# A change to a kernel

A Trainium2 kernel in Tile for eight cores. Each change is traced through the code before it is run; then its result is given, and at the end why.

## The inputs

From the reference program:

~~~python
kernel_name = 'mk_adj_ffn_d1_adj_r2_12a894'
_drawn_inputs = setup_float32
def setup_float32(seed: int=0):
    np.random.seed(seed)
    _w = jnp.asarray
    def _rec_inputs():
        import jax
        import jax.numpy as jnp
        _gk = jax.random.key(0)
        x = -0.0005207 + 1.001 * jax.random.normal(jax.random.fold_in(_gk, 1), (4096, 128), jnp.float32)
        _a = jax.random.bernoulli(jax.random.fold_in(_gk, 2), 0.00195312, (4096, 4096))
        _af = _a.astype(jnp.float32)
        adj = _af
        return (x, adj)
    x, adj = _rec_inputs()
    def _L0_gnn_setup():
        import jax, jax.numpy as jnp
        import numpy as np
        N, M, D = (4096, 4096, 128)
        GAMMA = 0.1
        NEG = -9000000000000000.0
        XAVIER_GAIN = 1.414
        key = jax.random.key(0)
        k1, k2, k3, k4, k5 = jax.random.split(key, 5)
        input1 = jax.random.normal(k1, (N, D), dtype=jnp.float32)
        input2 = jax.random.normal(k2, (M, D), dtype=jnp.float32)
        adj = (jax.random.uniform(k3, (N, M)) < 0.004).astype(jnp.float32)
        std = XAVIER_GAIN * float(np.sqrt(2.0 / (D + 1)))
        a1 = jax.random.normal(k4, (D, 1), dtype=jnp.float32) * std
        a2 = jax.random.normal(k5, (D, 1), dtype=jnp.float32) * std
        return {'input1': input1, 'input2': input2, 'adj': adj, 'a1': a1, 'a2': a2}
    _L0_gnn_all = _L0_gnn_setup()
    _L0_gnn_in = {k: v for k, v in _L0_gnn_all.items() if k in ('input2', 'a1', 'a2')}
    del _L0_gnn_all
    def _L0_ffn_setup():
        import jax, jax.numpy as jnp
        import numpy as np
        IN_CH = 128
        OUT_CH = 128
        key = jax.random.key(0)
        kx, kw, kb = jax.random.split(key, 3)
        x = jax.random.normal(kx, (8, 2048, IN_CH), dtype=jnp.float32)
        bound = 1.0 / np.sqrt(IN_CH)
        weight = jax.random.uniform(kw, (OUT_CH, IN_CH), dtype=jnp.float32, minval=-bound, maxval=bound)
        bias = jax.random.uniform(kb, (OUT_CH,), dtype=jnp.float32, minval=-bound, maxval=bound)
        return {'x': x, 'weight': weight, 'bias': bias}
    _L0_ffn_all = _L0_ffn_setup()
    _L0_ffn_in = {k: v for k, v in _L0_ffn_all.items() if k in ('weight', 'bias')}
    del _L0_ffn_all
    return {'x': x, 'adj': adj, 'L0_gnn_input2': _L0_gnn_in['input2'], 'L0_gnn_a1': _L0_gnn_in['a1'], 'L0_gnn_a2': _L0_gnn_in['a2'], 'L0_ffn_weight': _L0_ffn_in['weight'], 'L0_ffn_bias': _L0_ffn_in['bias']}
def setup_float32(seed=0):
    import zlib
    import numpy as np
    out = dict(_drawn_inputs(seed))
    spreads = {}
    factors = {'L0_ffn_bias': 3.466}
    for name, (base, spread) in spreads.items():
        noise = np.random.default_rng([zlib.crc32(name.encode()), seed]).standard_normal(out[name].shape)
        drawn = base * np.exp(spread * noise) if base else spread * noise
        out[name] = jnp.asarray(drawn.astype(out[name].dtype))
    for name, factor in factors.items():
        out[name] = (out[name] * factor).astype(out[name].dtype)
    return out
def setup_inputs():
    return {k: jnp.asarray(v).astype(jnp.bfloat16) for k, v in setup_float32(0).items()}
~~~

## The kernel

This version passes the check below.

~~~python
import math
import concourse.bass as bass
import concourse.tile as tile
from concourse import mybir
from concourse.masks import make_identity
BF = mybir.dt.bfloat16
F32 = mybir.dt.float32
I32 = mybir.dt.int32
ALU = mybir.AluOpType
ACT = mybir.ActivationFunctionType
AX = mybir.AxisListType
ET = mybir.EngineType
PSUM = bass.MemoryType.PSUM
N_IT = 4
N_JT = 32
LOG_SCALE = 72.0 * math.log(2.0)
LN_EPS = 1e-5
T_LIMIT = 20.0
RHO_LIMIT = 2.0 ** 25
NEG_BIG = -3.0e38
DEN_TINY = 2.0 ** -110
SETS = (range(0, 7), range(7, 12), range(12, 17), range(17, 22), range(22, 27), range(27, 32))
D1, P, A, D2, D3, D4 = SETS
CUT = 12
def input_shard_spec():
    return {
        "x": (("core_a", "core_b", "hbm"), None),
        "adj": (("core_a", "core_b", "hbm"), None),
    }
def kernel(tc, ins, outs):
    nc = tc.nc
    x, adj, vin = ins["x"], ins["adj"], ins["L0_gnn_input2"]
    a1, a2, wf, bias = ins["L0_gnn_a1"], ins["L0_gnn_a2"], ins["L0_ffn_weight"], ins["L0_ffn_bias"]
    out = outs[0]
    with (
        tc.tile_pool(name="const", bufs=1) as cp,
        tc.tile_pool(name="big", bufs=1) as bp,
        tc.tile_pool(name="work", bufs=2) as wp,
        tc.tile_pool(name="dram", bufs=1, space=bass.MemoryType.DRAM) as dp,
        tc.tile_pool(name="tp", bufs=2, space=PSUM) as tpp,
        tc.tile_pool(name="acc", bufs=1, space=PSUM) as accp,
        tc.tile_pool(name="misc", bufs=1, space=PSUM) as mp,
        tc.manual_schedule(engines={ET.PE, ET.DVE, ET.Activation, ET.SP, ET.Pool}),
    ):
        nc.scalar.preload_act_table_set("natural_log_exp_and_others")
        xs = cp.tile([128, N_IT, 128], BF, name="xs")
        nc.sync.dma_start(out=xs[:], in_=x[:, :].rearrange("(t p) d -> p t d", p=128))
        a1s = cp.tile([128, 1], BF, name="a1s")
        a2s = cp.tile([128, 1], BF, name="a2s")
        nc.scalar.dma_start(out=a1s[:], in_=a1[:, :])
        nc.scalar.dma_start(out=a2s[:], in_=a2[:, :])
        ws = cp.tile([128, 128], BF, name="ws")
        nc.scalar.dma_start(out=ws[:], in_=wf[:, :])
        bs = cp.tile([1, 128], BF, name="bs")
        nc.scalar.dma_start(out=bs[:], in_=bias[:].rearrange("(a d) -> a d", a=1))
        vT = [bp.tile([128, 1, 2048], BF, name=f"vT{h}") for h in range(2)]
        for h in range(2):
            nc.sync.dma_start_transpose(out=vT[h][:], in_=vin[h * 2048:(h + 1) * 2048, :])
        PIECES = {it: (((0, N_JT),) if it == 2 else ((0, CUT), (CUT, N_JT))) for it in range(N_IT)}
        aTt = {}
        for it in range(N_IT):
            for lo, hi in PIECES[it]:
                aTt[it, lo] = bp.tile([128, hi - lo, 128], BF, name=f"aT{it}_{lo}")
                nc.sync.dma_start_transpose(out=aTt[it, lo][:], in_=adj[it * 128:(it + 1) * 128, lo * 128:hi * 128])
        def aT(it, lo, hi):
            for a, b in PIECES[it]:
                if a <= lo and hi <= b:
                    return aTt[it, a][:, lo - a:hi - a, :]
        warm = cp.tile([128, 128], BF, name="warm")
        nc.vector.memset(warm[:], 1.0)
        ones = cp.tile([128, 512], BF, name="ones")
        nc.vector.memset(ones[:], 1.0)
        nls = cp.tile([128, 1], F32, name="nls")
        nc.vector.memset(nls[:], -LOG_SCALE)
        epsc = cp.tile([128, 1], F32, name="epsc")
        nc.vector.memset(epsc[:], LN_EPS)
        tiny = cp.tile([128, 1], F32, name="tiny")
        nc.vector.memset(tiny[:], 1e-30)
        tinyd = cp.tile([128, 1], F32, name="tinyd")
        nc.vector.memset(tinyd[:], DEN_TINY * 2.0 ** 40)
        ident = cp.tile([128, 128], BF, name="ident")
        make_identity(nc, ident[:])
        identf = cp.tile([128, 128], F32, name="identf")
        make_identity(nc, identf[:])
        va = []
        for g in range(4):
            vg = bp.tile([128, 8, 130], BF, name=f"va{g}")
            nc.gpsimd.memset(vg[:, :, 128:130], 1.0)
            va.append(vg)
        wm = accp.tile([128, 512], F32, name="wm", tag="acc2")
        for _ in range(42):
            nc.tensor.matmul(wm[:, 0:128], lhsT=warm[:], rhs=warm[:], start=True, stop=True)
        ea = cp.tile([128, N_JT], F32, name="ea")
        eb = cp.tile([128, N_JT], F32, name="eb")
        t_all = cp.tile([128, N_JT], F32, name="t_all")
        t2 = cp.tile([128, N_JT], F32, name="t2")
        tps = mp.tile([128, N_JT], F32, name="tps", tag="m")
        tvs, accs = {}, {}
        def v_cols(jt):
            return vT[jt // 16][:, 0, (jt % 16) * 128:(jt % 16) * 128 + 128]
        def v_dot(g):
            for jt in range(g * 8, g * 8 + 8):
                nc.tensor.matmul(tps[:, jt:jt + 1], lhsT=v_cols(jt), rhs=a2s[:],
                                 start=(jt == 0), stop=(jt % 8 == 7), skip_group_check=True)
        def v_back(g):
            tvs[g] = tpp.tile([128, 1024], BF, name="tv", tag="tp")
            for b in range(8):
                nc.tensor.transpose(tvs[g][:, b * 128:(b + 1) * 128], v_cols(g * 8 + b), ident[:])
        def v_aug(g):
            nc.scalar.activation(va[g][:, :, 0:128], tvs[g][:].rearrange("p (b d) -> p b d", b=8), ACT.Copy)
        def v_exp(h):
            hs = slice(h * 16, (h + 1) * 16)
            nc.scalar.activation(ea[:, hs], tps[:, hs], ACT.Exp, bias=nls[:])
            nc.scalar.activation(eb[:, hs], tps[:, hs], ACT.Exp, bias=nls[:], scale=0.2)
        def product(it, jts, lhs, reg, first, last):
            if it not in accs:
                accs[it] = accp.tile([128, 512], F32, name=f"acc{it}", tag=f"acc{it}")
            for jt in jts:
                nc.tensor.matmul(accs[it][:, reg * 256:reg * 256 + 129], lhsT=lhs(jt),
                                 rhs=va[jt // 8][:, jt % 8, 0:129],
                                 start=(first and jt == 0), stop=(last and jt == N_JT - 1), skip_group_check=True)
        LO, HI = range(0, CUT), range(CUT, N_JT)
        def agg(it, jts=range(N_JT)):
            product(it, jts, lambda jt: aT(it, jt, jt + 1)[:, 0, :], 0, True, True)
        a1r = cp.tile([128, 128], BF, name="a1r")
        a1f = cp.tile([128, 1], F32, name="a1f")
        st = cp.tile([128, N_IT, 6], F32, name="st")
        mv = cp.tile([128, N_IT, 2], F32, name="mv")
        rs = cp.tile([128, N_IT], F32, name="rs")
        xn = cp.tile([128, N_IT, 128], BF, name="xn")
        xT = cp.tile([128, 512], BF, name="xT")
        rho = cp.tile([128, 512], BF, name="rho")
        chk = cp.tile([128, 2], F32, name="chk")
        xmb = cp.tile([128, N_IT, 128], F32, name="xmb")
        x0 = cp.tile([128, N_IT, 128], F32, name="x0")
        us = [bp.tile([128, len(r), 512], BF, name=f"u{r[0]}") for r in SETS]
        def u(jt):
            for r, t in zip(SETS, us):
                if jt in r:
                    return t[:, jt - r[0], :]
        def upper(eng, jts):
            for jt in jts:
                eng.tensor_scalar(out=u(jt), in0=rho[:], scalar1=ea[:, jt:jt + 1], scalar2=eb[:, jt:jt + 1],
                                  op0=ALU.mult, op1=ALU.max)
        def upper_act(jts):
            lrs = [wp.tile([128, 512], F32, name="lr", bufs=4) for _ in jts]
            for jt, lr in zip(jts, lrs):
                nc.scalar.activation(lr[:], sp[:], ACT.Relu, bias=t_all[:, jt:jt + 1])
            for jt, lr in zip(jts, lrs):
                nc.scalar.activation(u(jt), lr[:], ACT.Exp, scale=0.8, bias=t2[:, jt:jt + 1])
        for t in range(N_IT):
            nc.vector.bn_stats(out=st[:, t, :], in_=xs[:, t, :])
        for t in range(N_IT):
            nc.vector.bn_aggr(out=mv[:, t, :], in_=st[:, t, :])
        nc.scalar.activation(rs[:], mv[:, :, 1], ACT.Ln, bias=epsc[:])
        nc.scalar.activation(rs[:], rs[:], ACT.Exp, scale=-0.5)
        wst = cp.tile([128, 1], F32, name="wst")
        wc = cp.tile([128, 128], BF, name="wc")
        nc.scalar.activation(wc[:], ws[:], ACT.Copy, scale=1.0 / 128.0, accum_out=wst[:])
        nc.gpsimd.tensor_scalar(out=wc[:], in0=ws[:], scalar1=wst[:], scalar2=None, op0=ALU.subtract)
        nc.vector.tensor_copy(out=a1f[:], in_=a1s[:])
        nc.vector.tensor_scalar(out=a1r[:], in0=ones[:, 0:128], scalar1=a1f[:], scalar2=None, op0=ALU.mult)
        for t in range(N_IT):
            nc.vector.tensor_scalar(out=xn[:, t, :], in0=xs[:, t, :], scalar1=mv[:, t, 0:1], scalar2=rs[:, t:t + 1],
                                    op0=ALU.subtract, op1=ALU.mult)
        def center(its):
            for it in its:
                nc.vector.tensor_scalar(out=x0[:, it, :], in0=xs[:, it, :], scalar1=mv[:, it, 0:1], scalar2=None,
                                        op0=ALU.subtract)
        misc = accp.tile([128, 512], F32, name="misc", tag="acc3")
        bb = cp.tile([128, 128], F32, name="bb")
        wT = cp.tile([128, 128], BF, name="wT")
        nc.tensor.matmul(misc[:, 128:256], lhsT=ones[0:1, 0:128], rhs=bs[:], start=True, stop=True)
        v_back(0)
        tx = tpp.tile([128, 1024], BF, name="tx", tag="tp")
        for t in range(N_IT):
            nc.tensor.transpose(tx[:, t * 128:(t + 1) * 128], xn[:, t, :], ident[:])
        nc.vector.tensor_copy(out=xT[:], in_=tx[:, 0:512])
        v_dot(0)
        v_dot(1)
        sp = mp.tile([128, 512], F32, name="sp", tag="sp")
        nc.tensor.matmul(sp[:], lhsT=a1r[:], rhs=xT[:], start=True, stop=True)
        nc.scalar.activation(bb[:], misc[:, 128:256], ACT.Copy)
        v_aug(0)
        v_exp(0)
        center(range(0, 2))
        for it in range(N_IT):
            nc.vector.tensor_scalar(out=xmb[:, it, :], in0=bb[:], scalar1=mv[:, it, 0:1], scalar2=None, op0=ALU.add)
        nc.scalar.activation(rho[:], sp[:], ACT.Exp, scale=0.8, accum_out=chk[:, 0:1])
        upper(nc.vector, range(0, 2))
        v_dot(2)
        v_dot(3)
        v_back(1)
        v_exp(1)
        nc.scalar.activation(t_all[:], tps[:], ACT.Copy)
        nc.vector.tensor_scalar(out=t2[:], in0=t_all[:], scalar1=0.2, scalar2=-LOG_SCALE, op0=ALU.mult, op1=ALU.add)
        v_aug(1)
        upper(nc.gpsimd, P)
        v_back(2)
        okc = cp.tile([128, 2], BF, name="okc")
        flag = cp.tile([1, 1], I32, name="flag")
        nc.vector.tensor_reduce(out=chk[:, 1:2], in_=t_all[:], axis=AX.X, op=ALU.max, apply_absolute_value=True)
        upper(nc.vector, range(2, 3))
        nc.vector.tensor_scalar(out=okc[:, 0:1], in0=chk[:, 1:2], scalar1=T_LIMIT, scalar2=None, op0=ALU.is_le)
        nc.vector.scalar_tensor_tensor(out=okc[:, 1:2], in0=chk[:, 0:1], scalar=RHO_LIMIT, in1=okc[:, 0:1],
                                       op0=ALU.is_le, op1=ALU.mult)
        nc.tensor.matmul(misc[0:1, 0:1], lhsT=okc[:, 1:2], rhs=ones[:, 0:1], start=True, stop=True)
        upper(nc.vector, range(3, 4))
        nc.vector.tensor_scalar(out=flag[:], in0=misc[0:1, 0:1], scalar1=127.5, scalar2=None, op0=ALU.is_lt)
        upper(nc.vector, D1[4:])
        v_back(3)
        agg(0, LO)
        tw = tpp.tile([128, 1024], BF, name="tw", tag="tp")
        nc.tensor.transpose(tw[:, 0:128], wc[:], ident[:])
        v_aug(2)
        v_aug(3)
        upper_act(A[:2])
        nc.scalar.activation(wT[:], tw[:, 0:128], ACT.Copy)
        upper_act(A[2:])
        unsafe = nc.values_load(flag[0:1, 0:1], engines=[ET.DVE, ET.SP, ET.Activation], min_val=0, max_val=1)
        with tc.If(unsafe > 0):
            t_dram = dp.tile([4096], F32, name="t_dram")
            m_dram = dp.tile([512], F32, name="m_dram")
            with tc.tile_pool(name="slow", bufs=1) as fp:
                nc.sync.dma_start(out=t_dram[:].rearrange("(c p) -> p c", p=128), in_=t_all[:])
                s_bc = fp.tile([128, 512], F32, name="s_bc")
                nc.scalar.activation(s_bc[:], sp[:], ACT.Copy)
                t_bc = fp.tile([128, 1024], F32, name="t_bc")
                rows = fp.tile([128, 1024], BF, name="rows")
                pen = fp.tile([128, 1024], F32, name="pen")
                mt = fp.tile([128, N_IT, 4], F32, name="mt")
                for g in range(4):
                    gs = slice(g * 1024, (g + 1) * 1024)
                    nc.sync.dma_start(out=t_bc[:], in_=t_dram[gs].rearrange("(a n) -> a n", a=1).broadcast_to([128, 1024]))
                    for it in range(N_IT):
                        nc.sync.dma_start(out=rows[:], in_=adj[it * 128:(it + 1) * 128, gs])
                        nc.vector.tensor_scalar(out=pen[:], in0=rows[:], scalar1=0.0, scalar2=NEG_BIG,
                                                op0=ALU.is_le, op1=ALU.mult)
                        nc.vector.tensor_tensor(out=pen[:], in0=pen[:], in1=t_bc[:], op=ALU.add)
                        nc.vector.tensor_reduce(out=mt[:, it, g:g + 1], in_=pen[:], axis=AX.X, op=ALU.max)
                mt2 = fp.tile([128, N_IT], F32, name="mt2")
                nc.vector.tensor_reduce(out=mt2[:], in_=mt[:], axis=AX.X, op=ALU.max)
                nc.sync.dma_start(out=m_dram[:].rearrange("(t p) -> p t", p=128), in_=mt2[:])
                m = fp.tile([128, 512], F32, name="m")
                nc.sync.dma_start(out=m[:], in_=m_dram[:].rearrange("(a n) -> a n", a=1).broadcast_to([128, 512]))
                nc.vector.tensor_tensor(out=m[:], in0=m[:], in1=s_bc[:], op=ALU.add)
                nc.vector.scalar_tensor_tensor(out=m[:], in0=m[:], scalar=0.2, in1=m[:], op0=ALU.mult, op1=ALU.max)
                for jt in range(N_JT):
                    z = fp.tile([128, 512], F32, name="z")
                    nc.vector.tensor_scalar(out=z[:], in0=s_bc[:], scalar1=t_all[:, jt:jt + 1], scalar2=None, op0=ALU.add)
                    nc.vector.scalar_tensor_tensor(out=z[:], in0=z[:], scalar=0.2, in1=z[:], op0=ALU.mult, op1=ALU.max)
                    nc.vector.tensor_tensor(out=z[:], in0=z[:], in1=m[:], op=ALU.subtract)
                    nc.vector.tensor_scalar(out=z[:], in0=z[:], scalar1=0.0, scalar2=-200.0, op0=ALU.min, op1=ALU.max)
                    nc.scalar.activation(z[:], z[:], ACT.Exp, bias=nls[:])
                    nc.vector.tensor_copy(out=u(jt), in_=z[:])
        ys, qs = {}, {}
        def epi_y(it):
            qs[it] = wp.tile([128, 2], F32, name="q", bufs=4)
            ys[it] = wp.tile([128, 128], F32, name="y", bufs=4)
            nc.scalar.activation(ys[it][:], accs[it][:, 0:128], ACT.Copy, scale=0.9)
            last = it == N_IT - 1
            nc.scalar.activation(qs[it][:, 0:1], accs[it][:, 128:129], ACT.Ln, scale=0.1 * (1.0 if last else 2.0 ** 40),
                                 bias=tiny[:])
            if last:
                nc.scalar.activation(qs[it][:, 0:1], qs[it][:, 0:1], ACT.Exp, scale=-1.0)
            nc.gpsimd.tensor_tensor(out=ys[it][:], in0=ys[it][:], in1=x0[:, it, :], op=ALU.add)
        mine = bp.tile([128, N_IT, 128], BF, name="mine")
        every = bp.tile([128, N_IT, 1024], BF, name="every")
        w = [bp.tile([128, N_JT, 128], BF, name=f"w{it}") for it in range(N_IT)]
        def weights(it, lo, hi):
            for r, t in zip(SETS, us):
                if lo in r:
                    nc.vector.tensor_tensor(out=w[it][:, lo:hi, :], in0=aT(it, lo, hi),
                                            in1=t[:, lo - r[0]:hi - r[0], it * 128:(it + 1) * 128], op=ALU.min)
        def att(it, jts):
            product(it, jts, lambda jt: w[it][:, jt, :], 1, False, True)
        N_ALT = 2
        zs, rss, svs, zTs = {}, {}, {}, {}
        incs = []
        def epi_c(it):
            q, den = qs[it], accs[it][:, 384:385]
            if it < N_IT - 1:
                nc.scalar.activation(q[:, 1:2], den, ACT.Ln, bias=tinyd[:], scale=2.0 ** 40)
                nc.scalar.activation(q[:, 1:2], q[:, 1:2], ACT.Exp, scale=-1.0, bias=q[:, 0:1])
            else:
                nc.vector.tensor_scalar(out=q[:, 1:2], in0=den, scalar1=DEN_TINY, scalar2=q[:, 0:1],
                                        op0=ALU.max, op1=ALU.mult)
                nc.vector.reciprocal(out=q[:, 1:2], in_=q[:, 1:2])
        def epi_z(it):
            z = zs[it] = wp.tile([128, 128], F32, name="z", bufs=4)
            if it < N_ALT:
                cn = wp.tile([128, 128], F32, name="cn")
                nc.scalar.activation(cn[:], accs[it][:, 256:384], ACT.Copy, scale=qs[it][:, 1:2])
                nc.gpsimd.tensor_tensor(out=z[:], in0=cn[:], in1=ys[it][:], op=ALU.add)
            else:
                nc.vector.scalar_tensor_tensor(out=z[:], in0=accs[it][:, 256:384], scalar=qs[it][:, 1:2],
                                               in1=ys[it][:], op0=ALU.mult, op1=ALU.add)
            nc.gpsimd.tensor_tensor(out=xmb[:, it, :], in0=z[:], in1=xmb[:, it, :], op=ALU.add)
        def epi_bn(it):
            svs[it] = wp.tile([128, 8], F32, name="sv", bufs=4)
            nc.vector.bn_stats(out=svs[it][:, 0:6], in_=zs[it][:])
        def epi_ag(it):
            nc.vector.bn_aggr(out=svs[it][:, 6:8], in_=svs[it][:, 0:6])
        def epi_t(it):
            t = tpp.tile([128, 512], F32, name="zT", tag="tp")
            nc.tensor.transpose(t[:, 0:128], zs[it][:], identf[:])
            zTs[it] = wp.tile([128, 128], BF, name="zTs", bufs=4)
            nc.scalar.activation(zTs[it][:], t[:, 0:128], ACT.Copy)
        def epi_r(it):
            r = rss[it] = wp.tile([128, 1], F32, name="rr", bufs=4)
            nc.scalar.activation(r[:], svs[it][:, 7:8], ACT.Ln, bias=epsc[:])
            nc.scalar.activation(r[:], r[:], ACT.Exp, scale=-0.5)
        def epi_f(it):
            nc.tensor.matmul(accs[it][:, 0:128], lhsT=zTs[it][:], rhs=wT[:], start=True, stop=True)
        def wts(it, r):
            weights(it, r[0], r[-1] + 1)
        def step(it, r):
            wts(it, r)
            att(it, r)
        def upper_safe(r):
            with tc.If(unsafe == 0):
                upper(nc.vector, r)
        step(0, D1)
        agg(0, HI)
        upper_safe(D2)
        step(0, D2)
        agg(1, LO)
        step(1, D1)
        upper_safe(D3)
        agg(1, HI)
        step(0, D3)
        step(1, D2)
        step(1, D3)
        upper_safe(D4)
        center(range(2, N_IT))
        epi_y(0)
        epi_y(1)
        step(0, A)
        step(0, P)
        step(0, D4)
        epi_c(0)
        epi_z(0)
        step(1, A)
        step(1, P)
        step(1, D4)
        epi_c(1)
        epi_z(1)
        agg(2)
        epi_y(2)
        step(2, D1)
        epi_t(0)
        epi_bn(0)
        epi_ag(0)
        epi_r(0)
        step(2, P)
        epi_f(0)
        epi_t(1)
        epi_bn(1)
        epi_ag(1)
        epi_r(1)
        step(2, A)
        epi_f(1)
        with tc.collective(replica_groups=[list(range(8))], shared_outs=[every[:]], sems=N_IT) as cc:
            def epi_o(it):
                if it < N_ALT:
                    fr = wp.tile([128, 128], F32, name="fr")
                    nc.scalar.activation(fr[:], accs[it][:, 0:128], ACT.Copy, scale=rss[it][:])
                    nc.gpsimd.tensor_tensor(out=mine[:, it, :], in0=fr[:], in1=xmb[:, it, :], op=ALU.add)
                else:
                    nc.vector.scalar_tensor_tensor(out=mine[:, it, :], in0=accs[it][:, 0:128], scalar=rss[it][:],
                                                   in1=xmb[:, it, :], op0=ALU.mult, op1=ALU.add)
                incs.append(cc.remote_dma_broadcast_einops(every[:, it], mine[:, it], remote_sem=cc.sems[it],
                                                           repeat="R (a b) f -> S (R a) (b f)", sizes={"a": 16, "b": 8}))
            epi_o(0)
            epi_o(1)
            step(2, D2)
            step(2, D3)
            step(2, D4)
            epi_c(2)
            agg(3, LO)
            step(3, D1)
            epi_z(2)
            epi_bn(2)
            epi_ag(2)
            step(3, P)
            epi_t(2)
            epi_r(2)
            agg(3, HI)
            epi_f(2)
            epi_y(3)
            step(3, A)
            step(3, D2)
            step(3, D3)
            epi_o(2)
            step(3, D4)
            epi_c(3)
            epi_z(3)
            epi_t(3)
            epi_bn(3)
            epi_ag(3)
            epi_r(3)
            epi_f(3)
            epi_o(3)
            for it in range(N_IT):
                cc.wait_inc(cc.sems[it], incs[it], acquire=[every[:, it]])
                nc.sync.dma_start(out=out[:, :].rearrange("(r t a b) d -> t r a (b d)", r=8, a=16, b=8)[it],
                                  in_=every[:, it])
~~~

## The check

Each version is built for the chip and then run in the instruction-level simulator with its race detector on. The run must end, and the outputs must be finite and agree with the reference within bounds. A version can fail by a data race, a semaphore race, a deadlock, NaN or inf, wrong values, a read of memory that it has not written, or a refusal by the build. The simulator fills memory that was never written with NaN and refuses most reads of bytes that still belong to an earlier tile. Tile gives a tile its slot at its first write; tiles of one tag take their slots in the order in which the code first writes them, while other ready work may be reordered; a deadlock over slots is found when the kernel is built.

## Change 1, to the kernel above

~~~diff
--- before.py
+++ after.py
@@ -197,6 +197,7 @@
         v_aug(1)
         upper(nc.gpsimd, P)
         v_back(2)
+        agg(0, LO)
         okc = cp.tile([128, 2], BF, name="okc")
         flag = cp.tile([1, 1], I32, name="flag")
         nc.vector.tensor_reduce(out=chk[:, 1:2], in_=t_all[:], axis=AX.X, op=ALU.max, apply_absolute_value=True)
@@ -209,7 +210,6 @@
         nc.vector.tensor_scalar(out=flag[:], in0=misc[0:1, 0:1], scalar1=127.5, scalar2=None, op0=ALU.is_lt)
         upper(nc.vector, D1[4:])
         v_back(3)
-        agg(0, LO)
         tw = tpp.tile([128, 1024], BF, name="tw", tag="tp")
         nc.tensor.transpose(tw[:, 0:128], wc[:], ident[:])
         v_aug(2)
@@ -331,34 +331,39 @@
         step(0, D3)
         step(1, D2)
         step(1, D3)
+        step(0, A)
+        step(1, A)
+        step(0, P)
+        step(1, P)
+        epi_y(0)
+        epi_y(1)
         upper_safe(D4)
         center(range(2, N_IT))
-        epi_y(0)
-        epi_y(1)
-        step(0, A)
-        step(0, P)
+        agg(2)
+        epi_y(2)
         step(0, D4)
         epi_c(0)
         epi_z(0)
-        step(1, A)
-        step(1, P)
         step(1, D4)
         epi_c(1)
         epi_z(1)
-        agg(2)
-        epi_y(2)
         step(2, D1)
-        epi_t(0)
+        step(2, P)
+        step(2, A)
+        step(2, D2)
+        step(2, D3)
+        step(2, D4)
         epi_bn(0)
         epi_ag(0)
-        epi_r(0)
-        step(2, P)
-        epi_f(0)
-        epi_t(1)
         epi_bn(1)
         epi_ag(1)
+        epi_t(0)
+        epi_r(0)
+        epi_t(1)
         epi_r(1)
-        step(2, A)
+        epi_c(2)
+        agg(3, LO)
+        epi_f(0)
         epi_f(1)
         with tc.collective(replica_groups=[list(range(8))], shared_outs=[every[:]], sems=N_IT) as cc:
             def epi_o(it):
@@ -373,26 +378,21 @@
                                                            repeat="R (a b) f -> S (R a) (b f)", sizes={"a": 16, "b": 8}))
             epi_o(0)
             epi_o(1)
-            step(2, D2)
-            step(2, D3)
-            step(2, D4)
-            epi_c(2)
-            agg(3, LO)
             step(3, D1)
+            step(3, P)
+            agg(3, HI)
             epi_z(2)
             epi_bn(2)
             epi_ag(2)
-            step(3, P)
             epi_t(2)
             epi_r(2)
-            agg(3, HI)
-            epi_f(2)
             epi_y(3)
             step(3, A)
             step(3, D2)
+            epi_f(2)
             step(3, D3)
+            step(3, D4)
             epi_o(2)
-            step(3, D4)
             epi_c(3)
             epi_z(3)
             epi_t(3)
~~~

### Trace

1. Hunks in order.
 - Hunk 1: `agg(0, LO)` is inserted after `v_back(2)`: tag acc0, `va[0]`, `va[1]`, `aT0_0`.
 - Hunk 2: its old position after `v_back(3)` is removed.
 - Hunk 3: for rows 0 and 1, `step` on A and P and `epi_y` go before `upper_safe(D4)`; `agg(2)`, `epi_y(2)` go before `step(0, D4)`; all `step(2, …)` go before `epi_t(0)`; `epi_c(2)` and `agg(3, LO)` leave the collective block. Touched, among others: acc0 to acc3, tag tp, q, y, z, zTs, rr, sv.
 - Hunk 4: inside the block, `step(3, P)` and `agg(3, HI)` go before `epi_z(2)`; `epi_f(2)` goes after `step(3, D2)`; `epi_o(2)` goes after `step(3, D4)`.

2. Are the operands of the earlier `agg(0, LO)` written? LO is jt 0..11, so `va[jt // 8]` is va[0] for 0..7 and va[1] for 8..11. `v_aug(0)` and `v_aug(1)` stand above it, and the gpsimd memset fills columns 128:130. `aT(0, 11, 12)` falls in piece (0, 12), loaded by SP. Every operand has its writer earlier in the code.

3. Can that placement close a loop over tp slots? First writes are tv0, tx, tv1, tv2, tv3, tw with two slots. tv1 and tv2 take the slots of tv0 and tx, after `v_aug(0)` and the xT copy; tv3 takes tv1's after `v_aug(1)`; tw takes tv2's after `v_aug(2)`. PE now waits for `v_aug(1)` in the aggregation; that needs only `v_back(1)`, earlier on PE. tw waits for `v_aug(2)`, an ACT instruction that needs `v_back(2)`. The later okc matmul delays only DVE's flag, and no ACT work before `values_load` needs that flag. The graph stays acyclic.

4. PSUM bits in acc0: `start=(first and jt == 0)` clears the bank at jt 0. Region 1 (columns 256:385) is first written by `step(0, D1)`, later, with start False, so it overwrites on clear bits and then adds. The Trainium skill's PSUM page gives exactly this for disjoint columns in one bank. Row 2: `agg(2)` precedes `step(2, D1)`. Row 3: `agg(3, LO)` precedes `step(3, D1)`; HI never starts again. No start falls inside an unfinished sum.

5. Does the new set order lose a partial or a stop? Row 0 runs D1, D2, D3, A, P, D4: 7+5+5+5+5+5 = 32 tiles, jt 31 in D4 last. Row 2 runs D1, P, A, D2, D3, D4; row 3 D1, P, A, D2, D3, D4. Each is complete before its `epi_c`.

6. Are u for A and P ready ahead of `upper_safe(D4)`? P comes from gpsimd and A from ACT, both before the If; the slow branch rewrites all 32 earlier as well. D4 is written by `upper_safe(D4)` before `step(0, D4)`. Sets A and P never depend on the moved If.

7. `epi_y(0)` reads acc0 columns 0:129 after jt 31 of `agg(0, HI)`. att(0, P) precedes it in the same bank; Tile orders accesses of one bank, so there is no collision. `epi_y(2)` reads `x0[:, 2]`; `center(range(2, N_IT))` stands before it. q, y, z, sv, rr have four buffers for four rows, so none waits on reuse.

8. Does `epi_f` destroy something unread? It writes columns 0:128 with start True. `epi_f(0)` follows `epi_y(0)`, `epi_c(0)` and `epi_z(0)`, and no att(0) follows. Row 1 is alike. `epi_f(2)` needs zTs2, hence `epi_z(2)`, which has read 256:384; all six row-2 sets precede it. Data left unread: none.

9. `agg(3, LO)` takes acc3 from misc: its readers are the bb copy and the flag, both far earlier. acc2 passes from wm, whose writers are PE only. zT0 to zT3 are first written in order; zT2 reuses zT0's slot after its ACT copy, which reads that transpose.

10. Could queues block one another? PE runs epi_t(0), epi_t(1), agg(3, LO), epi_f(0). epi_t needs z from gpsimd, which needs cn from ACT after `epi_c`, which needs att D4, earlier on PE. ACT's `epi_c(2)` needs att(2, D4), issued before epi_t. DVE's `epi_bn(0)` trails the row-2 weights, which wait only on u and aT. `epi_y(3)` follows agg(3, HI). Each edge points backward in the code.

11. Collective: broadcasts are still issued as rows 0, 1, 2, 3, each with `cc.sems[it]` and the same waits. `epi_o(2)` reads acc2, rr2 and xmb2, all ready before it. Semaphore counts are untouched.

12. Weighing: no fault was found. The riskiest access is the early `agg(0, LO)` reading va[1], closed by `v_aug(1)` above it; next is `epi_f(2)`'s bank clear, closed by its chain through `epi_z(2)`. A pass is expected.

Verdict before the run: it passes the check (chance of passing: 92 in 100).

### Result

The version passed the check.

## Why change 1 passed

A near version read memory that it had not written, or went out of bounds:

~~~text
concourse.bass_interp.WorkerFailure: Worker process crashed during simulation: 1 (exit code 1), 2 (exit code 1), 3 (exit code 1), 4 (exit code 1), 5 (exit code 1), 6 (exit code 1), 7 (exit code 1), 8 (exit code 1)
Worker 1 raised RuntimeError: Attempt to read data for sbuf tensor x0_233 (id: 46) accessed memory that's uninitialized
(The other workers' errors are in this exception's `raised`, and on stderr.)
~~~

From that version to this one:

~~~diff
--- before.py
+++ after.py
@@ -339,4 +339,5 @@
         epi_y(1)
         upper_safe(D4)
+        center(range(2, N_IT))
         agg(2)
         epi_y(2)
@@ -347,5 +348,4 @@
         epi_c(1)
         epi_z(1)
-        center(range(2, N_IT))
         step(2, D1)
         step(2, P)
~~~

Change 1 brings `epi_y(2)` forward, ahead of `step(0, D4)`. Its last instruction, the gpsimd `tensor_tensor` with `in1=x0[:, it, :]`, reads `x0[:, 2, :]`. The only writer of rows 2 and 3 of `x0` is `center(range(2, N_IT))`; the earlier `center(range(0, 2))` fills rows 0 and 1 alone. In the passing version that call stands after `upper_safe(D4)` and before `agg(2)` and `epi_y(2)`, so the write comes first in the code and the read depends on it.

The near version differs only in that call, which stood after `epi_z(1)`, below `epi_y(2)`. Its message names tile `x0_233` as read while uninitialized. It does not name the instruction; by elimination it is that gpsimd add, since only `epi_y` reads `x0`, `epi_y(0)` and `epi_y(1)` read rows already written, and `epi_y(3)` comes after the call.

The deciding rule comes from the code and the message: outside a loop, a read placed above the only writer of its rows has no write to wait for and meets unwritten bytes, as here, or bytes that still belong to an earlier tile.

The other moves hold. `v_aug(1)` fills `va[1]` before the early `agg(0, LO)`. All six sets of row 2 reach the PSUM bank before `epi_c(2)` reads it, and `epi_f(2)` comes only after `epi_z(2)`.

On a chip. No chip run of this version is shown, and a pass in the simulator leaves that open.

The trace in hindsight. Step 7 decided it: it found that `epi_y(2)` reads `x0[:, 2]` and that `center(range(2, N_IT))` stands before it. Step 12 ranked the `va[1]` read as riskiest instead; the near run shows the `x0` read breaking when one line moves.

Step 3 is false in "delays only DVE's flag": PE's `v_back(3)` is queued behind the okc matmul and DVE's `upper(nc.vector, D1[4:])` behind the flag. Neither closes a cycle, so its conclusion stands. Step 10's "Each edge points backward in the code" holds for the edges it lists, but not for the slot edge of step 3: the transpose into `tw` waits for `v_aug(2)`, which is written below it. That ACT work does not wait for `tw`, so this edge closes no cycle either.

The counts recheck: 7 + 5·5 = 32 tiles for rows 0, 2 and 3. The pass settles, for the simulator, the doubts about tp slots, queue order and the bank clears. No step rested on left-out lines.

To carry over. When an epilogue call moves earlier in a kernel that splits a helper's writes over several calls, check for each row it reads that the call writing that row still stands above it.
